# A change to a kernel

A Trainium2 kernel in raw Bass for eight cores. Each change is traced through the code before it is run; then its result is given, and at the end why.

## The inputs

From the reference program:

~~~python
kernel_name = 'mk_audio_tower_d1_tok_audfeat256_r4_fd2af5'
~~~

The reference program's inputs, by name, type and shape, before any split over the cores:

~~~text
x: float32 [32, 750, 64]
L0_tok_w: float32 [5, 1, 64]
L0_tok_b: float32 [64]
L0_tok_gamma: float32 [64]
L0_tok_beta: float32 [64]
L0_tok_alpha: float32 [64]
L0_attn_f_in_w: float32 [256, 64]
L0_attn_f_conv_w: float32 [128, 4]
L0_attn_f_conv_b: float32 [128]
L0_attn_f_xproj_w: float32 [48, 128]
L0_attn_f_dt_w: float32 [128, 16]
L0_attn_f_dt_b: float32 [128]
L0_attn_f_A_log: float32 [128, 16]
L0_attn_f_D: float32 [128]
L0_attn_f_out_w: float32 [64, 128]
L0_attn_b_in_w: float32 [256, 64]
L0_attn_b_conv_w: float32 [128, 4]
L0_attn_b_conv_b: float32 [128]
L0_attn_b_xproj_w: float32 [48, 128]
L0_attn_b_dt_w: float32 [128, 16]
L0_attn_b_dt_b: float32 [128]
L0_attn_b_A_log: float32 [128, 16]
L0_attn_b_D: float32 [128]
L0_attn_b_out_w: float32 [64, 128]
L0_ffn_gate_w: float32 [64, 8]
L0_ffn_gate_b: float32 [8]
L0_ffn_W1: float32 [8, 64, 128]
L0_ffn_b1: float32 [8, 128]
L0_ffn_W2: float32 [8, 128, 64]
L0_ffn_b2: float32 [8, 64]
~~~

## The kernel

This version passes the check below. Parts that the changes do not touch are left out, as marked.

~~~python
from contextlib import ExitStack
import concourse.bass as bass
from concourse import mybir
ALU = mybir.AluOpType
ACT = mybir.ActivationFunctionType
AX = mybir.AxisListType
F32 = mybir.dt.float32
P = 128
CORES = 8
ALL_CLIPS, TOKENS, CH = 32, 375, 64
CLIPS = ALL_CLIPS // CORES
PAIRS = CLIPS // 2
T = TOKENS
TAPS = 5
DIN, NSTATE, RANK, CTAPS = 128, 16, 16, 4
PAD = CTAPS - 1
SHIFT = CTAPS // 2
TP = T + SHIFT
ND, NN = 32, 4
DG, NG = DIN // ND, NSTATE // NN
UNITS = 2 * CLIPS
RING = 4
STEPS = UNITS * DG
EXPERTS, HID = 8, 128
CHUNKS, CT = 3, 125
ST_SLOTS = 6
PAIR, EPAIRS = 2, EXPERTS // 2
AHEAD, DEC_SLOTS = 4, 5
FIRST_TAP, LATER_TAPS = (1, 0, 1), ((0, 1, 0), (2, 1, 1), (3, 0, 2), (4, 1, 2))
LOG_MARGIN = 2.0 ** -23
HALF_ROOT = 0.5 ** 0.5
NATURAL, SILU, GELU = "natural_log_exp_and_others", "silu_and_others", "gelu_and_others"
COLS = {}
for _name, _n in (("tok_w", TAPS), ("tok_b", 1), ("gamma", 1), ("beta", 1), ("alpha", 1), ("conv_b", 2), ("dt_b", 2),
                  ("D", 2), ("a_log", 2 * DG * NG), ("b1", EXPERTS), ("eps_clip", 1), ("eps_ln", 1), ("one", 1), ("minus_margin", 1)):
    COLS[_name] = (sum(n for _, n in COLS.values()), _n)
NCOLS = sum(n for _, n in COLS.values())
SHAPES = {
# ... lines 39 to 44 left out
GROUPS = ((0, 1), (1, 1), (2, 2), (4, 2), (6, 2))
AWAITED = 2
GROUP_OF = {first + i: m for m, (first, count) in enumerate(GROUPS) for i in range(count)}
def hid(c, first, last):
    return [("hid", c, e) for e in range(first, last)]
def warm(first, last):
    return [("warm", i) for i in range(first, last)]
BEFORE = {
    'pe': [('warm', 0), ('warm', 1), ('warm', 2), ('wdt',), ('warm', 3), ('warm', 4), ('warm', 5), ('warm', 6), ('warm', 7),
        ('warm', 8), ('mean', 0), ('warm', 9), ('gvar', 0), ('warm', 10), ('warm', 11), ('warm', 12), ('warm', 13),
        ('warm', 14), ('cen', 0), ('cen', 1), ('warm', 15), ('warm', 16), ('var', 0), ('var', 1), ('x', 0), ('x', 1),
        ('x', 2), ('x', 3), ('dt', 0), ('bc', 0), ('dt', 1), ('bc', 1), ('du', 0), ('du', 1), ('mean', 1), ('gvar', 1),
        ('spread', 0), ('warm', 17), ('spread', 1), ('warm', 18), ('spread', 2), ('dt', 2), ('warm', 19), ('warm', 20),
        ('warm', 21), ('spread', 3), ('dt', 3), ('warm', 22)],
    'act': [('conv', 0), ('wdt',), ('conv', 1), ('gvar', 0), ('cen', 0), ('cen', 1), ('var', 0), ('var', 1), ('x', 0),
        ('x', 1), ('x', 2), ('x', 3), ('dt', 0), ('softplus', 0), ('dt', 1), ('softplus', 1), ('gvar', 1), ('half wo',),
        ('spread', 0), ('spread', 1), ('spread', 2), ('dt', 2), ('spread', 3), ('dt', 3), ('cen', 2), ('cen', 3),
        ('softplus', 2), ('bc', 2)],
    'pool': [('series', 2), ('excess', 2)],
    'dve': [('conv', 0), ('mean', 0), ('prelu', 0), ('un', 0), ('un', 1), ('conv', 1), ('bc', 0), ('delta', 0), ('du', 0),
        ('delta', 1), ('bc', 1), ('mean', 1)],
}
BESIDE = {
    'pe': {
        1: [('cen', 2), ('bc', 2), ('cen', 3), ('warm', 24), ('var', 2), ('warm', 25), ('bc', 3)],
        3: [('warm', 23), ('var', 3)],
        5: [('z', 0), ('z', 1), ('z', 2)],
        6: [('sum', 0), ('z', 3), ('x', 4), ('x', 5), ('z', 4)],
        7: [('x', 6), ('x', 7), ('z', 5), ('z', 6), ('z', 7)],
        9: [('sum', 1)],
        10: [('dt', 4), ('dt', 5), ('bc', 4), ('bc', 5), ('out', 0)],
        12: [('ecen', 0), ('dt', 6), ('evar', 0)],
        13: [('dt', 7), ('sum', 2), ('bc', 6)],
        15: [('logit', 0)],
        17: [('bc', 7), ('hid', 0, 0), ('sum', 3)],
# ... lines 80 to 85 left out
        24: [('cwt', 0), ('hid', 1, 1), ('sum', 5), ('base', 0), ('hid', 1, 2)],
        26: [('hid', 1, 3), ('hid', 1, 4), ('hid', 1, 5), ('hid', 1, 6), ('out', 2)],
        27: [('hid', 1, 7), ('ecen', 2), ('exp', 1, 0)],
        29: [('sum', 6), ('cwt', 1), ('evar', 2), ('exp', 1, 1), ('exp', 1, 2), ('exp', 1, 3), ('logit', 2)],
        31: [('hid', 2, 0), ('hid', 2, 1), ('base', 1), ('hid', 2, 2), ('hid', 2, 3), ('hid', 2, 4), ('hid', 2, 5),
            ('hid', 2, 6), ('exp', 2, 0), ('exp', 2, 1), ('late warm', 0), ('hid', 2, 7), ('late warm', 1), ('sum', 7),
            ('cwt', 2), ('out', 3), ('late warm', 2), ('ecen', 3), ('exp', 2, 2), ('evar', 3), ('late warm', 3),
            ('exp', 2, 3), ('late base', 2), ('logit', 3), ('hid', 3, 0), ('hid', 3, 1), ('hid', 3, 2), ('hid', 3, 3),
            ('last exp', 0), ('late warm', 4), ('hid', 3, 4), ('hid', 3, 5), ('last exp', 1), ('hid', 3, 6), ('hid', 3, 7),
            ('last exp', 2), ('cwt', 3), ('last exp', 3), ('late base', 3), ('late warm', 5)],
    },
    'act': {
        0: [('relu', 2)],
        1: [('var', 2), ('bc', 3)],
        3: [('var', 3), ('z', 0), ('z', 1), ('z', 2)],
        4: [('z', 3), ('x', 4), ('x', 5), ('z', 4), ('x', 6), ('x', 7), ('z', 5), ('z', 6), ('z', 7)],
        6: [('dt', 4), ('dt', 5), ('bc', 4), ('softplus', 3), ('bc', 5)],
        7: [('add', 0)],
        10: [('ecen', 0), ('relu', 3), ('dt', 6), ('dt', 7), ('evar', 0)],
# ... lines 105 to 116 left out
    'dve': {
# ... lines 118 to 126 left out
        (22, 1): [('prod', 0, 0)],
        (22, 2): [('eun', 1)],
        (22, 3): [('prod', 0, 1), ('gate', 4)],
        (23, 1): [('prod', 0, 2)],
        (24, 0): [('prod', 0, 3)],
        (25, 3): [('result', 0)],
        (26, 0): [('gate', 5)],
        (29, 0): [('prod', 1, 0)],
        (29, 2): [('eun', 2)],
        (30, 0): [('prod', 1, 1), ('prod', 1, 2)],
        (30, 1): [('gate', 6), ('prod', 1, 3)],
        (31, 0): [('result', 1)],
        (31, 2): [('gating', 2)],
    },
    'pool': {
        0: [('total', 2)],
        3: [('du', 2)],
        10: [('series', 3), ('excess', 3), ('total', 3)],
        13: [('du', 3), ('series', 4), ('excess', 4)],
        15: [('total', 4)],
# ... lines 147 to 152 left out
AFTER = {
    'dve': [('prod', 2, 0), ('prod', 2, 1), ('gate', 7), ('prod', 2, 2), ('eun', 3), ('prod', 2, 3), ('gating', 3),
        ('result', 2), ('prod', 3, 0), ('prod', 3, 1), ('last sum', 0), ('prod', 3, 2), ('last sum', 1), ('last sum', 2),
        ('prod', 3, 3), ('last sum', 3), ('last sum', 4), ('last sum', 5)],
}
GATING_AT = {0: (68, 85), 1: (93, 111), 2: (121, 150)}
LAST_SUMS = 6
GATING_OPS = 16
GATING_EARLY = 13
BELOW_ALL = 3e38
JOB_KINDS = {"mean", "gvar", "cen", "var", "wdt", "x", "z", "dt", "bc", "spread", "out", "ecen", "evar", "logit", "cwt", "hid",
             "exp", "base"}
ORDER = BEFORE["pe"] + [e for s in range(STEPS) for e in BESIDE["pe"].get(s, [])] + AFTER.get("pe", [])
NUMBER = {job: i for i, job in enumerate(e for e in ORDER if e[0] in JOB_KINDS)}
def clip_and_direction(n):
    return divmod(n, 2)
def layouts(np, i):
    f = np.float32
    both = lambda a: np.concatenate([a, a], axis=0)
    arrays = {"x": i["x"].reshape(PAIRS, 2, TOKENS, 2, CH).transpose(0, 1, 4, 3, 2).reshape(PAIRS, P, 2, TOKENS)}
    cols = np.zeros((P, NCOLS), f)
    def put(name, value, k=0):
        value = np.asarray(value).reshape(P, -1)
        at = COLS[name][0] + k
        cols[:, at:at + value.shape[1]] = value
# ... lines 178 to 222 left out
    sum_n = np.zeros((P, ND), f)
    sum_n[row, d_of] = 1
# ... lines 225 to 231 left out
def build(nc, d, out, bc_dram, dl_dram):
    with ExitStack() as ctx:
        def sb(name, shape):
            return ctx.enter_context(nc.sbuf_tensor(name, shape, F32))
        def ps(name, shape):
            return ctx.enter_context(nc.psum_tensor(name, shape, F32))
        def sem(name):
            return ctx.enter_context(nc.semaphore(name))
# ... lines 240 to 248 left out
        skip = sb("skip", [P, 2, P])
        wdt = sb("wdt", [P, 2, DIN])
        decay = sb("decay", [P, 2, 2 * DG * NG])
        cen, sq, rstd = (sb(n, [P, 2, TP]) for n in ("cen", "sq", "rstd"))
        un = sb("un", [P, CLIPS, T + 2 * PAD])
        xs, sz = (sb(n, [P, UNITS, T]) for n in ("xs", "sz"))
        delta = sb("delta", [P, 2, T])
        du = sb("du", [P, RING, T])
        bc = sb("bc", [2 * NSTATE, 2, T])
# ... lines 258 to 261 left out
        states = sb("states", [P, ST_SLOTS, NG, T])
        yz = sb("yz", [P, 2, T])
        eun = sb("eun", [P, T])
        hidden = sb("hidden", [P, EXPERTS, T])
        logits, probs, candidate, second_choice = (
            sb(n, [CT, CHUNKS, EXPERTS]) for n in ("logits", "probs", "candidate", "second_choice"))
        weight = sb("weight", [CT, CLIPS, CHUNKS, EXPERTS])
        weight_t = sb("weight_t", [CHUNKS * EXPERTS, CT])
        prod = x_or_prod[0:CT].rearrange("p (e c n) -> p e c n", e=EXPERTS, c=CHUNKS)
        result = sb("result", [CT, 2, CHUNKS, CH])
        negative = eun
        ps_du = ps("ps_du", [P, 2, 512])
        ps_y = ps("ps_y", [P, 512])
        ps_b = ps("ps_b", [P, 3 * 512])
        ps_job = ps("ps_job", [P, 2, 512])
        spare = ps_b[0:CT, NG * T:NG * T + CHUNKS + EXPERTS + CHUNKS * EXPERTS]
        of_token = spare[:, 0:CHUNKS]
        rank = spare[:, CHUNKS:CHUNKS + EXPERTS].unsqueeze(1).to_broadcast([CT, CHUNKS, EXPERTS])
        first_choice = spare[:, CHUNKS + EXPERTS:].rearrange("p (c e) -> p c e", c=CHUNKS)
        loaded = {n: sem("in_" + n) for n in SHAPES}
        x_in = [sem(f"x_in{q}") for q in range(PAIRS)]
        x_zeroed = sem("x_zeroed")
        pads_zeroed = sem("pads_zeroed")
        weighted_last = sem("weighted_last")
        tap_added = [sem(f"tap_added{q}") for q in range(PAIRS)]
        stat_step = sem("stat_step")
        deviation_step = sem("deviation_step")
        clip_std_ready = sem("clip_std_ready")
        prelu_step = sem("prelu_step")
        prelu_done = sem("prelu_done")
        pool_weights = sem("pool_weights")
        act_decay = sem("act_decay")
        job_ready = sem("job_ready")
        job_taken = [sem("job_taken0"), sem("job_taken1")]
        sq_ready = sem("sq_ready")
        log_var_made = sem("log_var_made")
        rstd_ready = sem("rstd_ready")
        abs_ready = sem("abs_ready")
        exp_ready = sem("exp_ready")
        hsq_ready = sem("hsq_ready")
        log_made = sem("log_made")
        half_ready = sem("half_ready")
        series_ready = sem("series_ready")
# ... lines 305 to 310 left out
        du_ready = sem("du_ready")
        d_in = [sem("d_in0"), sem("d_in1")]
        b_in0 = sem("b_in0")
        bc_in = [sem("bc_in0"), sem("bc_in1")]
        du_rep = sem("du_rep")
        decay_ready = sem("decay_ready")
        drive_ready = sem("drive_ready")
        state_ready = sem("state_ready")
        weighted = sem("weighted")
        summed = sem("summed")
        gated = sem("gated")
        wo_halved = sem("wo_halved")
        esq_ready = sem("esq_ready")
        elog_var_made = sem("elog_var_made")
        erstd_ready = sem("erstd_ready")
        last_exp = sem("last_exp")
        last_weighed = sem("last_weighed")
        late_base = sem("late_base")
        late_result = sem("late_result")
        last_summed = sem("last_summed")
        gathered = sem("gathered")
        gating = sem("gating")
        exps_ready = sem("exps_ready")
        rank_placed = sem("rank_placed")
        stored = [sem("stored0"), sem("stored1")]
        def col(name, k=0):
            at = COLS[name][0] + k
            return w["cols"][:, at:at + 1]
        def bank(job):
            return ps_job[:, NUMBER[job] % 2]
        def late_bank(n):
            return ps_du[:, 0] if n == CLIPS - 2 else ps_y
        def wait_base(eng, n):
            if n < CLIPS - 2:
                wait_job(eng, ("base", n))
            else:
                eng.wait_ge(late_base, n - (CLIPS - 3))
        def wait_result(eng, n):
            if n < CLIPS - 2:
                wait_taken(eng, ("base", n))
            else:
                eng.wait_ge(late_result, 1)
        def wait_job(eng, job):
            eng.wait_ge(job_ready, NUMBER[job] + 1)
        def taken(job):
            return job_taken[NUMBER[job] % 2]
        def wait_taken(eng, job):
            eng.wait_ge(taken(job), NUMBER[job] // 2 + 1)
        def wait(eng, semaphore, count):
            if count > 0:
                eng.wait_ge(semaphore, count)
        def wait_loaded(eng, *names):
            for name in names:
                eng.wait_ge(loaded[name], 16)
        def wait_xs(eng, n):
            wait_taken(eng, ("x", n))
        def ring(m):
            first, count = GROUPS[m]
            return slice(first % RING, first % RING + count)
        def pieces(m):
            first, count = GROUPS[m]
            return slice(first % 2, first % 2 + count)
        def seg(r):
            return slice(1, T) if r == 0 else slice(0, T - 1)
        block = ctx.enter_context(nc.Block())
        @block.sync
        def _(sp):
            def load(name):
                sp.dma_start(w[name][:], d[name]).then_inc(loaded[name], 16)
            def write_bc(m):
                first, count = GROUPS[m]
                for n in range(first, first + count):
                    wait_taken(sp, ("bc", n))
                sp.dma_start(bc_dram[:, first:first + count], bc[:, pieces(m)]).then_inc(bc_out, 16)
            def write_delta(m):
                first, count = GROUPS[m]
                sp.wait_ge(dl_ready, m + 1)
                sp.dma_start(dl_dram[:, first:first + count], delta[:, pieces(m)]).then_inc(dl_out, 16)
            def read_delta(n):
                sp.wait_ge(dl_out, 16 * (GROUP_OF[n] + 1))
                wait(sp, decay_ready, DG * (n - 2))
                for k in range(NN):
                    sp.dma_start(drep[ND * k:ND * k + ND, n % 2], dl_dram[:, n].rearrange("(g d) t -> d g t", g=DG))\
                      .then_inc(d_in[n % 2], 16)
            def read_bc(n):
                sp.wait_ge(bc_out, 16 * (GROUP_OF[n] + 1))
                wait(sp, drive_ready, 2 * DG * (n - 1))
                wait(sp, weighted, DG * (n - 1))
                for parts, done in ((slice(0, 1), b_in0), (slice(1, 2), bc_in[0])) if n == 0 else ((slice(0, 2), bc_in[n % 2]),):
                    for k in range(NN):
                        src = bc_dram[NSTATE * parts.start + k:NSTATE * parts.stop:NN, n].unsqueeze(0)
                        sp.dma_start(bcrep[ND * k:ND * k + ND, n % 2, parts].rearrange("p a b t -> p (a b) t"),
                                     src.to_broadcast([ND, src.shape[1], T])).then_inc(done, 16)
            sp.dma_start(x[:, 0, :, 1:T + 1], d["x"][0]).then_inc(x_in[0], 16)
            for name in ("average", "wx", "conv_rep", "xdt", "dtw", "wbc", "ident"):
# ... lines 406 to 428 left out
            for at in range(2):
                sp.wait_ge(stored[at], 16 * (CLIPS // 2))
        @block.tensor
        def _(pe):
            def mm(*args, **kw):
                return pe.matmul(*args, skip_group_check=True, **kw)
            def run(products, ready):
                for i, (o, weight, moving) in enumerate(products):
                    m = mm(o, weight, moving, start=(i == 0), stop=(i == len(products) - 1))
                m.then_inc(ready, 1)
            def job(entry):
                kind = entry[0]
                n = entry[1] if len(entry) > 1 else 0
                if kind == "du":
                    replicate_du(n)
                    return
                if kind == "sum":
                    sum_states(n)
                    return
                if kind == "late warm":
                    pe.wait_ge(drive_ready, 2 * STEPS)
                    mm(ps_du[:, 1, 0:P], w["average"][:], w["average"][:], start=True, stop=True)
                    return
                if kind == "warm":
                    wait_loaded(pe, "average")
                    mm(ps_y[:, T:T + P], w["average"][:], w["average"][:], start=True, stop=True)
                    return
                if kind in ("late base", "last exp"):
                    last_clip(entry)
                    return
                to = bank(entry)
                if kind == "mean":
                    pe.wait_ge(stat_step, 2 * n + 2)
                    wait_loaded(pe, "average")
                    products = [(to[:, 0:1], w["average"][:], mean_var[:, n, 0:1])]
                elif kind == "gvar":
# ... lines 465 to 477 left out
                elif kind == "x":
                    c, r = clip_and_direction(n)
                    wait_taken(pe, ("var", c))
                    pe.wait_ge(pads_zeroed, 1)
                    pe.wait_ge(pool_weights, 2)
# ... lines 483 to 515 left out
                                 w["ident"][0:CT, 0:CT])]
                elif kind == "hid":
                    e = entry[2]
                    wait_taken(pe, ("evar", n))
                    wait_loaded(pe, "w1")
                    products = [(to[:, 0:T], w["w1"][:, e], eun[:])]
                elif kind == "exp":
                    wait_pair(n, entry[2])
                    products = None
                else:
                    wait_loaded(pe, "b2")
                    wait_taken(pe, ("cwt", n))
                    products = None
                wait(pe, taken(entry), NUMBER[entry] // 2)
                if products is not None:
                    run(products, job_ready)
                elif kind == "out":
                    rows = slice(CH * (n % 2), CH * (n % 2) + CH)
                    mm(to[rows, 0:T], w["ident"][rows, rows], h[rows, n // 2], start=True, stop=False)
                    pe.wait_ge(wo_halved, 1)
                    for r in range(2):
                        pe.wait_ge(gated, 2 * n + r + 1)
                        m = mm(to[rows, 0:T], w["wo"][:, r], yz[:, r], start=False, stop=(r == 1))
                    m.then_inc(job_ready, 1)
                elif kind == "cen":
                    for copy in range(2):
                        rows = slice(CH * copy, CH * copy + CH)
                        m = mm(to[rows, 0:TP], w["twin"][:, n % 2, rows], h_padded[:, n // 2, SHIFT * copy:SHIFT * copy + TP],
                               start=True, stop=True)
                    m.then_inc(job_ready, 1)
                elif kind == "wdt":
                    for r in range(2):
                        m = mm(to[:, DIN * r:DIN * r + DIN], w["xdt"][:, r], w["dtw"][:, r], start=True, stop=True)
                    m.then_inc(job_ready, 1)
                elif kind == "logit":
                    for ch in range(CHUNKS):
                        m = mm(to[0:CT, EXPERTS * ch:EXPERTS * ch + EXPERTS], eun[:, ch:T:CHUNKS], w["gate_w"][:],
                               start=True, stop=True)
                    m.then_inc(job_ready, 1)
                elif kind == "exp":
                    pair_outputs(to, entry[2]).then_inc(job_ready, 1)
                else:
                    start_base(to, n).then_inc(job_ready, 1)
            def wait_pair(n, pair):
                for e in range(PAIR * pair, PAIR * pair + PAIR):
                    wait_taken(pe, ("hid", n, e))
                wait_loaded(pe, "w2")
            def pair_outputs(to, pair):
                for i in range(PAIR):
                    for ch in range(CHUNKS):
                        at = (i * CHUNKS + ch) * CH
                        m = mm(to[0:CT, at:at + CH], hidden[:, PAIR * pair + i, ch:T:CHUNKS], w["w2"][:, PAIR * pair + i],
                               start=True, stop=True)
                return m
            def start_base(to, n):
                rows = slice(CH * (n % 2), CH * (n % 2) + CH)
                mm(to[0:CT, 0:CHUNKS * CH], weight_t[:], w["b2"][:], start=True, stop=False)
                for ch in range(CHUNKS):
                    m = mm(to[0:CT, CH * ch:CH * ch + CH], h[rows, n // 2, ch:T:CHUNKS], w["ident"][rows, rows],
                           start=False, stop=(ch == CHUNKS - 1))
                return m
            def last_clip(entry):
                n = CLIPS - 1
                if entry[0] == "last exp":
                    pair = entry[1]
                    wait_pair(n, pair)
                    if pair == 2:
                        pe.wait_ge(gating, GATING_OPS * (n + 1))
                    if pair >= 3:
                        pe.wait_ge(last_weighed, pair - 2)
                    pair_outputs(ps_b[:, 512 * (pair % 3):512 * (pair % 3) + 512], pair).then_inc(last_exp, 1)
                else:
                    n = entry[1]
                    wait_loaded(pe, "b2")
                    wait_taken(pe, ("cwt", n))
                    pe.wait_ge(drive_ready, 2 * STEPS)
                    start_base(late_bank(n), n).then_inc(late_base, 1)
            def replicate_du(step):
                n, g = divmod(step, DG)
                if step == 0:
                    wait_loaded(pe, "sel_d")
                pe.wait_ge(du_ready, GROUP_OF[n] + 1)
                wait(pe, drive_ready, 2 * (step - 1))
                mm(ps_du[:, step % 2, 0:T], w["sel_d"][:, g], du[:, n % RING], start=True, stop=True).then_inc(du_rep, 1)
            def sum_states(n):
                wait(pe, gated, n)
                mm(ps_y[:, 0:T], skip[:, n % 2], xs[:, n], start=True, stop=False)
                if n == UNITS - 1:
                    pe.wait_ge(weighted_last, 1)
                pe.wait_ge(weighted, DG * n + DG)
                for k in range(NG):
                    for g in range(DG):
                        m = mm(ps_y[ND * g:ND * g + ND, 0:T], w["sum_n"][:], states[:, (DG * n + g) % ST_SLOTS, k],
                               start=False, stop=(k == NG - 1))
                m.then_inc(summed, DG)
            for entry in BEFORE["pe"]:
                job(entry)
            wait_loaded(pe, "sum_n")
            pe.wait_ge(pool_weights, 4)
            for step in range(STEPS):
                if 0 < step < STEPS - 1:
                    replicate_du(step + 1)
                for entry in BESIDE["pe"].get(step, []):
                    job(entry)
# ... lines 620 to 622 left out
        def _(act):
            loaded_table = [None]
            def table(name):
                if loaded_table[0] != name:
                    act.preload_act_table_set(name)
                    loaded_table[0] = name
            def take(job, to, func=ACT.Copy, **kw):
                wait_job(act, job)
                rows, columns = to.shape
                act.activation(to, bank(job)[0:rows, 0:columns], func, **kw).then_inc(taken(job), 1)
            def beside(entry):
                kind = entry[0]
# ... lines 635 to 647 left out
                elif kind == "gvar":
                    table(NATURAL)
                    wait_job(act, entry)
                    act.activation(log_var[:, n:n + 1], bank(entry)[:, 0:1], ACT.Ln, bias=col("eps_clip")).then_inc(taken(entry), 1)
                    wait_taken(act, entry)
                    act.activation(scale[:, n:n + 1], log_var[:, n:n + 1], ACT.Exp, scale=-0.5).then_inc(clip_std_ready, 1)
                elif kind == "wdt":
                    wait_job(act, entry)
                    act.activation(wdt[:].rearrange("p a b -> p (a b)"), bank(entry)[:, 0:2 * DIN], ACT.Copy)\
                       .then_inc(taken(entry), 1)
                elif kind == "cen":
                    wait_job(act, entry)
                    if n > 1:
                        wait_taken(act, ("var", n - 2))
                    act.activation(sq[:, n % 2], bank(entry)[:, 0:TP], ACT.Square).then_inc(sq_ready, 1)
                    take(entry, cen[:, n % 2])
                elif kind == "var":
# ... lines 665 to 670 left out
                elif kind == "dt":
                    wait_job(act, entry)
                    wait(act, dl_ready, GROUP_OF[n] if GROUP_OF[n] >= AWAITED else 0)
                    act.activation(exp_part[:, n % 2], bank(entry)[:, 0:T], ACT.Abs, bias=col("dt_b", n % 2)).then_inc(abs_ready, 1)
                    if GROUP_OF[n] >= AWAITED:
                        take(entry, positive_part[:, n % 2], ACT.Relu, bias=col("dt_b", n % 2))
# ... lines 677 to 744 left out
            def decays(step):
                n, g = divmod(step, DG)
                r = n % 2
                act.wait_ge(d_in[n % 2], 16 * NN * (n // 2 + n % 2))
                wait(act, state_ready, 2 * (step - DEC_SLOTS + 1))
                table(NATURAL)
                for k in range(NG):
                    at = (r * DG + g) * NG + k
                    ins = act.activation(dec[:, step % DEC_SLOTS, k * T + 1:k * T + T], drep[:, n % 2, g, seg(r)], ACT.Exp,
                                         scale=decay[:, 1, at:at + 1])
                ins.then_inc(decay_ready, 1)
# ... lines 756 to 771 left out
        def _(v):
            def beside(entry):
# ... lines 774 to 794 left out
                elif kind == "prelu":
                    one = slice(n, n + 1)
                    v.wait_ge(clip_std_ready, n + 1)
                    wait_taken(v, ("mean", n))
                    v.tensor_scalar(scale[:, one], scale[:, one], col("gamma"), None, ALU.mult).then_inc(prelu_step, 1)
                    v.wait_ge(prelu_step, 4 * n + 1)
                    v.scalar_tensor_tensor(shift[:, one], clip_mean[:, one], scale[:, one], col("beta"), ALU.mult, ALU.subtract)\
# ... lines 802 to 805 left out
                    v.wait_ge(prelu_step, 4 * n + 3)
                    v.tensor_scalar(negative[:], h[:, n], 0.0, col("alpha"), ALU.min, ALU.mult).then_inc(prelu_step, 1)
                    v.wait_ge(prelu_step, 4 * n + 4)
                    v.scalar_tensor_tensor(h[:, n], h[:, n], 0.0, negative[:], ALU.max, ALU.add).then_inc(prelu_done, 1)
                elif kind == "un":
                    v.wait_ge(rstd_ready, n + 1)
                    v.tensor_tensor(un[:, n, PAD - SHIFT:PAD + T], cen[:, n % 2], bank(("var", n))[:, 0:TP], ALU.mult)\
                     .then_inc(taken(("var", n)), 1)
                elif kind == "delta":
                    at = pieces(n)
                    v.wait_ge(abs_ready, n + 1)
                    v.tensor_scalar(positive_part[:, at], bank(("dt", n))[:, 0:T].unsqueeze(1), col("dt_b", n), 0.0, ALU.add, ALU.max)\
                     .then_inc(taken(("dt", n)), 1)
                    v.wait_ge(exp_ready, n + 1)
                    v.tensor_scalar(series[:, at], exp_part[:, at], -0.5, 1.0, ALU.mult, ALU.add).then_inc(half_ready, 1)
                    v.wait_ge(half_ready, n + 1)
                    v.tensor_tensor(series[:, at], exp_part[:, at], series[:, at], ALU.mult).then_inc(series_ready, 1)
                    v.wait_ge(log_made, n + 1)
                    v.wait_ge(series_ready, n + 1)
# ... lines 825 to 828 left out
                elif kind == "du":
                    wait_xs(v, n)
                    v.wait_ge(dl_ready, n + 1)
                    v.tensor_tensor(du[:, ring(n)], delta[:, pieces(n)], xs[:, n:n + 1], ALU.mult).then_inc(du_ready, 1)
                elif kind == "bc":
                    wait_job(v, entry)
                    v.tensor_copy(bc[:, n % 2], bank(entry)[0:2 * NSTATE, 0:T]).then_inc(taken(entry), 1)
                elif kind == "eun":
                    v.wait_ge(erstd_ready, n + 1)
                    if n:
                        wait_job(v, ("hid", n - 1, EXPERTS - 1))
                    v.tensor_tensor(eun[:], cen[:, 0, 0:T], bank(("evar", n))[:, 0:T], ALU.mult).then_inc(taken(("evar", n)), 1)
                elif kind == "prod":
                    pair = entry[2]
                    if n < CLIPS - 1:
                        job = ("exp", n, pair)
                        wait_job(v, job)
                        outputs = bank(job)
                    else:
# ... lines 848 to 853 left out
                    ins = v.tensor_tensor(prod[:, experts],
                                          outputs[0:CT, 0:PAIR * CHUNKS * CH].rearrange("p (e c n) -> p e c n", e=PAIR, c=CHUNKS),
                                          weight[:, n, :, experts].rearrange("p c e -> p e c").unsqueeze(3)
                                          .to_broadcast([CT, PAIR, CHUNKS, CH]), ALU.mult)
                    ins.then_inc(taken(job) if n < CLIPS - 1 else last_weighed, 1)
                elif kind == "result":
                    wait_base(v, n)
                    v.wait_ge(gathered, 3 * n + 3)
                    wait(v, stored[n % 2], 16 * (n // 2))
                    early = n < CLIPS - 2
                    v.tensor_tensor(result[:, n % 2], token_rows(bank(("base", n)) if early else late_bank(n)), prod[:, 0], ALU.add)\
                     .then_inc(taken(("base", n)) if early else late_result, 1)
                elif kind == "last sum":
                    to = result[:, (CLIPS - 1) % 2]
                    if n == 3:
                        wait_base(v, CLIPS - 1)
                        wait(v, stored[(CLIPS - 1) % 2], 16 * ((CLIPS - 1) // 2))
                    v.wait_ge(last_weighed, min(n + 2, EPAIRS) if n < 2 else EPAIRS - 1 if n < 4 else EPAIRS)
                    wait(v, last_summed, n)
                    o, a, b = ((prod[:, 0:2], prod[:, 0:2], prod[:, 2:4]), (prod[:, 0:2], prod[:, 0:2], prod[:, 4:6]),
                               (prod[:, 0], prod[:, 0], prod[:, 1]), (to, token_rows(ps_y), prod[:, 0]),
                               (to, to, prod[:, 6]), (to, to, prod[:, 7]))[n]
                    v.tensor_tensor(o, a, b, ALU.add).then_inc(last_summed, 1)
                elif kind == "gate":
                    gate(n)
                elif kind == "gating":
                    for i in range(next_op[n], GATING_OPS + 1):
                        gating_op(n, i)
            def token_rows(tile):
                return tile[0:CT, 0:CHUNKS * CH].rearrange("p (c n) -> p c n", c=CHUNKS)
            next_op = [0] * CLIPS
            def gating_op(c, i):
# ... lines 886 to 891 left out
                if i == 0:
# ... lines 893 to 895 left out
                    v.tensor_tensor(logits[:], bank(("logit", c))[0:CT, 0:CHUNKS * EXPERTS].rearrange("p (a b) -> p a b", a=CHUNKS),
                                    w["gate_b"][:], ALU.add).then_inc(taken(("logit", c)), 1)
                    return
                if i == GATING_EARLY:
# ... lines 900 to 925 left out
            def between(step, point):
                for entry in BESIDE["dve"].get((step, point), []):
                    beside(entry)
                place = 4 * step + point
                for c, (first, then) in GATING_AT.items():
                    for i in range(next_op[c], GATING_OPS + 1):
                        if place == (first + i if i < GATING_EARLY else then + i - GATING_EARLY):
                            gating_op(c, i)
            def scan(step):
# ... lines 935 to 944 left out
                for i in range(2):
                    wait(v, state_ready, 2 * step - 1 + i)
                    part = slice(i * half, i * half + half)
                    v.tensor_tensor(ps_b[:, part].rearrange("p (a b) -> p a b", b=T),
                                    ps_du[:, step % 2, 0:T].unsqueeze(1).to_broadcast([P, NG // 2, T]),
                                    bcrep[:, n % 2, 0, NG // 2 * i:NG // 2 * i + NG // 2], ALU.mult).then_inc(drive_ready, 1)
                    between(step, i)
                if n == 0:
                    wait_taken(v, ("spread", g))
                else:
                    v.wait_ge(decay_ready, step - DG + 1)
                wait(v, summed, step - ST_SLOTS + 1)
                for i in range(2):
                    v.wait_ge(drive_ready, 2 * step + 1 + i)
                    part = slice(i * half, i * half + half)
                    order = slice(None) if r == 0 else slice(None, None, -1)
                    v.tensor_tensor_scan(states[:, step % ST_SLOTS].rearrange(flat)[:, part][:, order],
                                         dec[:, step % DEC_SLOTS, r + i * half:r + i * half + half][:, order],
                                         ps_b[:, part][:, order], 0.0, ALU.mult, ALU.add).then_inc(state_ready, 1)
                    between(step, 2 + i)
            def gate(n):
                c, r = clip_and_direction(n)
                v.wait_ge(summed, DG * n + DG)
                wait_taken(v, ("z", n))
                if c:
                    wait_job(v, ("out", c - 1))
                v.tensor_tensor(yz[:, r], ps_y[:, 0:T], sz[:, n], ALU.mult).then_inc(gated, 1)
            v.memset(dec[:, :, 0:NG * T + 1:T], 0.0)
            v.memset(un[:, :, 0:PAD - SHIFT], 0.0)
            v.memset(un[:, :, PAD + T:], 0.0)
            v.memset(h_padded[:, :, 0:SHIFT], 0.0)
            v.memset(h_padded[:, :, SHIFT + T:], 0.0).then_inc(pads_zeroed, 1)
            wait_loaded(v, "cols")
            for entry in BEFORE["dve"][:3]:
                beside(entry)
            wait_loaded(v, "rank")
# ... lines 981 to 993 left out
        def _(g):
            def beside(entry):
                kind = entry[0]
                n = entry[1] if len(entry) > 1 else 0
                if kind == "gather":
                    _, c, i = entry
                    if i == 0:
                        for pair in range(EPAIRS):
                            wait_taken(g, ("exp", c, pair))
                    wait(g, gathered, 3 * c + i)
                    half = EXPERTS >> (i + 1)
                    g.tensor_tensor(prod[:, 0:half], prod[:, 0:half], prod[:, half:2 * half], ALU.add).then_inc(gathered, 1)
                    return
                at = pieces(n)
# ... lines 1008 to 1020 left out
                else:
# ... lines 1022 to 1025 left out
                    if first >= RING:
                        g.wait_ge(du_rep, DG * (first + count - RING))
                    g.tensor_tensor(du[:, ring(n)], delta[:, at], xs[:, first:first + count], ALU.mult).then_inc(du_ready, 1)
            def weight_states(step):
                n = step // DG
                part = slice(0, NG if step < STEPS - 1 else NG // 2)
                g.wait_ge(bc_in[n % 2], 16 * NN * (n // 2 + 1))
                g.wait_ge(state_ready, 2 * step + (2 if step < STEPS - 1 else 1))
                g.tensor_tensor(states[:, step % ST_SLOTS, part], states[:, step % ST_SLOTS, part], bcrep[:, n % 2, 1, part], ALU.mult)\
                 .then_inc(weighted, 1)
# ... lines 1036 to 1041 left out
            for r in range(2):
                g.tensor_scalar(skip[:, r], w["ident"][:], col("D", r), None, ALU.mult).then_inc(pool_weights, 1)
            g.wait_ge(act_decay, 1)
            g.tensor_scalar(decay[:, 1], decay[:, 0], -1.0, None, ALU.mult).then_inc(pool_weights, 1)
            for entry in BEFORE.get("pool", []):
                beside(entry)
# ... lines 1048 to 1051 left out
def kernel(**inputs):
# ... lines 1053 to 1058 left out
    d = {n: nc.dram_tensor("in_" + n, a.shape, F32, kind="ExternalInput").ap() for n, a in per_core[0].items()}
    out = nc.dram_tensor("out", (CLIPS, TOKENS, CH), F32, kind="ExternalOutput").ap()
    bc_dram = nc.dram_tensor("bc_scratch", (2 * NSTATE, UNITS, TOKENS), F32, kind="Internal").ap()
    dl_dram = nc.dram_tensor("delta_scratch", (DIN, UNITS, TOKENS), F32, kind="Internal").ap()
# ... lines 1063 to 1067 left out
~~~

## The check

Each version is built for the chip and then run in the instruction-level simulator with its race detector on. The run must end, and the outputs must be finite and agree with the reference within bounds. A version can fail by a data race, a semaphore race, a deadlock, NaN or inf, wrong values, a read of memory that it has not written, or a refusal by the build. The simulator fills memory that was never written with NaN and refuses most reads of bytes that still belong to an earlier tile. The race detector takes semaphore waits and drains, with what follows from them, as order. Queue order serves between TensorE's matmuls and transposes, except in the row-tile case below; on another engine it does not order a compute instruction's write after an earlier compute instruction's read, whatever the distance. It also counts as data races, when nothing orders them, two engines on one PSUM bank and 32-partition quadrant, reads included; two matmuls from different row tiles of one tiling mode into one bank and quadrant; and two Pool instructions in which different Q7 cores both read or both write the same 16 partitions, the cores being counted from each operand's start partition. A wait on an engine's compute instruction covers its earlier compute instructions. Most reads of SBUF or PSUM bytes last written under another tensor's name are refused, padding included.

## Change 1, to the kernel above

~~~diff
--- before.py
+++ after.py
@@ -26,6 +26,7 @@
 ST_SLOTS = 6
 PAIR, EPAIRS = 2, EXPERTS // 2
 AHEAD, DEC_SLOTS = 4, 5
+BANKS = 3
 FIRST_TAP, LATER_TAPS = (1, 0, 1), ((0, 1, 0), (2, 1, 1), (3, 0, 2), (4, 1, 2))
 LOG_MARGIN = 2.0 ** -23
 HALF_ROOT = 0.5 ** 0.5
@@ -54,8 +55,8 @@
         ('warm', 8), ('mean', 0), ('warm', 9), ('gvar', 0), ('warm', 10), ('warm', 11), ('warm', 12), ('warm', 13),
         ('warm', 14), ('cen', 0), ('cen', 1), ('warm', 15), ('warm', 16), ('var', 0), ('var', 1), ('x', 0), ('x', 1),
         ('x', 2), ('x', 3), ('dt', 0), ('bc', 0), ('dt', 1), ('bc', 1), ('du', 0), ('du', 1), ('mean', 1), ('gvar', 1),
-        ('spread', 0), ('warm', 17), ('spread', 1), ('warm', 18), ('spread', 2), ('dt', 2), ('warm', 19), ('warm', 20),
-        ('warm', 21), ('spread', 3), ('dt', 3), ('warm', 22)],
+        ('spread', 0), ('spread', 1), ('spread', 2), ('dt', 2),
+        ('spread', 3), ('dt', 3), ],
     'act': [('conv', 0), ('wdt',), ('conv', 1), ('gvar', 0), ('cen', 0), ('cen', 1), ('var', 0), ('var', 1), ('x', 0),
         ('x', 1), ('x', 2), ('x', 3), ('dt', 0), ('softplus', 0), ('dt', 1), ('softplus', 1), ('gvar', 1), ('half wo',),
         ('spread', 0), ('spread', 1), ('spread', 2), ('dt', 2), ('spread', 3), ('dt', 3), ('cen', 2), ('cen', 3),
@@ -66,8 +67,8 @@
 }
 BESIDE = {
     'pe': {
-        1: [('cen', 2), ('bc', 2), ('cen', 3), ('warm', 24), ('var', 2), ('warm', 25), ('bc', 3)],
-        3: [('warm', 23), ('var', 3)],
+        1: [('cen', 2), ('bc', 2), ('cen', 3), ('var', 2), ('bc', 3)],
+        3: [('var', 3)],
         5: [('z', 0), ('z', 1), ('z', 2)],
         6: [('sum', 0), ('z', 3), ('x', 4), ('x', 5), ('z', 4)],
         7: [('x', 6), ('x', 7), ('z', 5), ('z', 6), ('z', 7)],
@@ -92,7 +93,7 @@
             ('cwt', 2), ('out', 3), ('late warm', 2), ('ecen', 3), ('exp', 2, 2), ('evar', 3), ('late warm', 3),
             ('exp', 2, 3), ('late base', 2), ('logit', 3), ('hid', 3, 0), ('hid', 3, 1), ('hid', 3, 2), ('hid', 3, 3),
             ('last exp', 0), ('late warm', 4), ('hid', 3, 4), ('hid', 3, 5), ('last exp', 1), ('hid', 3, 6), ('hid', 3, 7),
-            ('last exp', 2), ('cwt', 3), ('last exp', 3), ('late base', 3), ('late warm', 5)],
+            ('last exp', 2), ('cwt', 3), ('last exp', 3), ('late base', 3), ],
     },
     'act': {
         0: [('relu', 2)],
@@ -133,8 +134,8 @@
         (26, 0): [('gate', 5)],
         (29, 0): [('prod', 1, 0)],
         (29, 2): [('eun', 2)],
-        (30, 0): [('prod', 1, 1), ('prod', 1, 2)],
-        (30, 1): [('gate', 6), ('prod', 1, 3)],
+        (30, 0): [('gate', 6), ('prod', 1, 1), ('prod', 1, 2)],
+        (30, 1): [('prod', 1, 3)],
         (31, 0): [('result', 1)],
         (31, 2): [('gating', 2)],
     },
@@ -161,7 +162,7 @@
 GATING_EARLY = 13
 BELOW_ALL = 3e38
 JOB_KINDS = {"mean", "gvar", "cen", "var", "wdt", "x", "z", "dt", "bc", "spread", "out", "ecen", "evar", "logit", "cwt", "hid",
-             "exp", "base"}
+             "exp", "base", "sum"}
 ORDER = BEFORE["pe"] + [e for s in range(STEPS) for e in BESIDE["pe"].get(s, [])] + AFTER.get("pe", [])
 NUMBER = {job: i for i, job in enumerate(e for e in ORDER if e[0] in JOB_KINDS)}
 def clip_and_direction(n):
@@ -271,9 +272,8 @@
         result = sb("result", [CT, 2, CHUNKS, CH])
         negative = eun
         ps_du = ps("ps_du", [P, 2, 512])
-        ps_y = ps("ps_y", [P, 512])
         ps_b = ps("ps_b", [P, 3 * 512])
-        ps_job = ps("ps_job", [P, 2, 512])
+        ps_job = ps("ps_job", [P, BANKS, 512])
         spare = ps_b[0:CT, NG * T:NG * T + CHUNKS + EXPERTS + CHUNKS * EXPERTS]
         of_token = spare[:, 0:CHUNKS]
         rank = spare[:, CHUNKS:CHUNKS + EXPERTS].unsqueeze(1).to_broadcast([CT, CHUNKS, EXPERTS])
@@ -292,7 +292,7 @@
         pool_weights = sem("pool_weights")
         act_decay = sem("act_decay")
         job_ready = sem("job_ready")
-        job_taken = [sem("job_taken0"), sem("job_taken1")]
+        job_taken = [sem(f"job_taken{b}") for b in range(BANKS)]
         sq_ready = sem("sq_ready")
         log_var_made = sem("log_var_made")
         rstd_ready = sem("rstd_ready")
@@ -317,8 +317,6 @@
         drive_ready = sem("drive_ready")
         state_ready = sem("state_ready")
         weighted = sem("weighted")
-        summed = sem("summed")
-        gated = sem("gated")
         wo_halved = sem("wo_halved")
         esq_ready = sem("esq_ready")
         elog_var_made = sem("elog_var_made")
@@ -337,9 +335,9 @@
             at = COLS[name][0] + k
             return w["cols"][:, at:at + 1]
         def bank(job):
-            return ps_job[:, NUMBER[job] % 2]
+            return ps_job[:, NUMBER[job] % BANKS]
         def late_bank(n):
-            return ps_du[:, 0] if n == CLIPS - 2 else ps_y
+            return ps_du[:, n - (CLIPS - 2)]
         def wait_base(eng, n):
             if n < CLIPS - 2:
                 wait_job(eng, ("base", n))
@@ -353,9 +351,9 @@
         def wait_job(eng, job):
             eng.wait_ge(job_ready, NUMBER[job] + 1)
         def taken(job):
-            return job_taken[NUMBER[job] % 2]
+            return job_taken[NUMBER[job] % BANKS]
         def wait_taken(eng, job):
-            eng.wait_ge(taken(job), NUMBER[job] // 2 + 1)
+            eng.wait_ge(taken(job), NUMBER[job] // BANKS + 1)
         def wait(eng, semaphore, count):
             if count > 0:
                 eng.wait_ge(semaphore, count)
@@ -442,16 +440,13 @@
                 if kind == "du":
                     replicate_du(n)
                     return
-                if kind == "sum":
-                    sum_states(n)
-                    return
                 if kind == "late warm":
                     pe.wait_ge(drive_ready, 2 * STEPS)
                     mm(ps_du[:, 1, 0:P], w["average"][:], w["average"][:], start=True, stop=True)
                     return
                 if kind == "warm":
                     wait_loaded(pe, "average")
-                    mm(ps_y[:, T:T + P], w["average"][:], w["average"][:], start=True, stop=True)
+                    mm(ps_b[:, 0:P], w["average"][:], w["average"][:], start=True, stop=True)
                     return
                 if kind in ("late base", "last exp"):
                     last_clip(entry)
@@ -522,11 +517,13 @@
                 elif kind == "exp":
                     wait_pair(n, entry[2])
                     products = None
+                elif kind == "sum":
+                    products = None
                 else:
                     wait_loaded(pe, "b2")
                     wait_taken(pe, ("cwt", n))
                     products = None
-                wait(pe, taken(entry), NUMBER[entry] // 2)
+                wait(pe, taken(entry), NUMBER[entry] // BANKS)
                 if products is not None:
                     run(products, job_ready)
                 elif kind == "out":
@@ -534,7 +531,7 @@
                     mm(to[rows, 0:T], w["ident"][rows, rows], h[rows, n // 2], start=True, stop=False)
                     pe.wait_ge(wo_halved, 1)
                     for r in range(2):
-                        pe.wait_ge(gated, 2 * n + r + 1)
+                        wait_taken(pe, ("sum", 2 * n + r))
                         m = mm(to[rows, 0:T], w["wo"][:, r], yz[:, r], start=False, stop=(r == 1))
                     m.then_inc(job_ready, 1)
                 elif kind == "cen":
@@ -554,6 +551,8 @@
                     m.then_inc(job_ready, 1)
                 elif kind == "exp":
                     pair_outputs(to, entry[2]).then_inc(job_ready, 1)
+                elif kind == "sum":
+                    sum_states(to, n)
                 else:
                     start_base(to, n).then_inc(job_ready, 1)
             def wait_pair(n, pair):
@@ -597,17 +596,16 @@
                 pe.wait_ge(du_ready, GROUP_OF[n] + 1)
                 wait(pe, drive_ready, 2 * (step - 1))
                 mm(ps_du[:, step % 2, 0:T], w["sel_d"][:, g], du[:, n % RING], start=True, stop=True).then_inc(du_rep, 1)
-            def sum_states(n):
-                wait(pe, gated, n)
-                mm(ps_y[:, 0:T], skip[:, n % 2], xs[:, n], start=True, stop=False)
+            def sum_states(to, n):
+                mm(to[:, 0:T], skip[:, n % 2], xs[:, n], start=True, stop=False)
                 if n == UNITS - 1:
                     pe.wait_ge(weighted_last, 1)
                 pe.wait_ge(weighted, DG * n + DG)
                 for k in range(NG):
                     for g in range(DG):
-                        m = mm(ps_y[ND * g:ND * g + ND, 0:T], w["sum_n"][:], states[:, (DG * n + g) % ST_SLOTS, k],
+                        m = mm(to[ND * g:ND * g + ND, 0:T], w["sum_n"][:], states[:, (DG * n + g) % ST_SLOTS, k],
                                start=False, stop=(k == NG - 1))
-                m.then_inc(summed, DG)
+                m.then_inc(job_ready, 1)
             for entry in BEFORE["pe"]:
                 job(entry)
             wait_loaded(pe, "sum_n")
@@ -871,7 +869,7 @@
                     v.wait_ge(last_weighed, min(n + 2, EPAIRS) if n < 2 else EPAIRS - 1 if n < 4 else EPAIRS)
                     wait(v, last_summed, n)
                     o, a, b = ((prod[:, 0:2], prod[:, 0:2], prod[:, 2:4]), (prod[:, 0:2], prod[:, 0:2], prod[:, 4:6]),
-                               (prod[:, 0], prod[:, 0], prod[:, 1]), (to, token_rows(ps_y), prod[:, 0]),
+                               (prod[:, 0], prod[:, 0], prod[:, 1]), (to, token_rows(late_bank(CLIPS - 1)), prod[:, 0]),
                                (to, to, prod[:, 6]), (to, to, prod[:, 7]))[n]
                     v.tensor_tensor(o, a, b, ALU.add).then_inc(last_summed, 1)
                 elif kind == "gate":
@@ -953,7 +951,8 @@
                     wait_taken(v, ("spread", g))
                 else:
                     v.wait_ge(decay_ready, step - DG + 1)
-                wait(v, summed, step - ST_SLOTS + 1)
+                if step >= ST_SLOTS:
+                    wait_job(v, ("sum", (step - ST_SLOTS) // DG))
                 for i in range(2):
                     v.wait_ge(drive_ready, 2 * step + 1 + i)
                     part = slice(i * half, i * half + half)
@@ -964,11 +963,11 @@
                     between(step, 2 + i)
             def gate(n):
                 c, r = clip_and_direction(n)
-                v.wait_ge(summed, DG * n + DG)
+                wait_job(v, ("sum", n))
                 wait_taken(v, ("z", n))
                 if c:
                     wait_job(v, ("out", c - 1))
-                v.tensor_tensor(yz[:, r], ps_y[:, 0:T], sz[:, n], ALU.mult).then_inc(gated, 1)
+                v.tensor_tensor(yz[:, r], bank(("sum", n))[:, 0:T], sz[:, n], ALU.mult).then_inc(taken(("sum", n)), 1)
             v.memset(dec[:, :, 0:NG * T + 1:T], 0.0)
             v.memset(un[:, :, 0:PAD - SHIFT], 0.0)
             v.memset(un[:, :, PAD + T:], 0.0)
~~~

### Trace

1. The diff, hunk by hunk.
 - `BANKS = 3` is added.
 - `BEFORE['pe']` loses warms 17 to 22; steps 1 and 3 lose warms 23 to 25; step 31 loses `('late warm', 5)`.
 - On DVE `('gate', 6)` moves from (30, 1) to the head of (30, 0).
 - `"sum"` joins `JOB_KINDS`, so `NUMBER` shifts.
 - `ps_y` goes and `ps_job` grows to three banks.
 - `job_taken` becomes three semaphores; `summed` and `gated` go.
 - `bank`, `taken`, `wait_taken` and the PE free-bank wait use `BANKS`.
 - `late_bank(n)` becomes `ps_du[:, n - (CLIPS - 2)]`.
 - Warms write `ps_b[:, 0:P]`.
 - `out` waits on the taking of sums; `sum_states` writes a job bank and increments `job_ready`.
 - Last sum 3, the scan's state-slot wait and `gate` are rewritten to match.

2. PSUM space. `ps_du` has 2 banks of 512 fp32, `ps_b` 3 and `ps_job` 3: exactly 8. The Trainium skill's PSUM page gives 8 banks of 2 KiB. It fits, with every job in one bank.

3. Can a warm hit `ps_b` while DVE uses it? The surviving warms are 0 to 16, and warm 16 precedes `('du', 0)` in the PE order. DVE's first drive reads `ps_du[:, 0, 0:T]`, produced by `.then_inc(du_rep, 1)`. The scan's first wait is among omitted lines, but the drive needs that increment, and a wait on it covers the earlier PE warms. The `spare` region starts at column 1500, in bank 2, while a warm touches bank 0. Warms 17 to 25, which would have met the drives, are gone.

4. `late_bank`. Clip 2 takes `ps_du[:, 0]` and clip 3 `ps_du[:, 1]`. Late warms also write `ps_du[:, 1]`; the last one left, number 4, precedes `('late base', 3)` on PE and contracts all 128 rows. `pe.wait_ge(drive_ready, 2 * STEPS)` keeps both after the last drive's read. DVE reads bank 1 in last sum 3 after `wait_base(v, CLIPS - 1)`, that is `late_base` >= 2. No PE write to the bank follows, since late warm 5 is removed. `result` for clip 2 reads bank 0. No collision is left here.

5. Semaphore counts. A job numbered k uses semaphore k % 3; its taker raises it to k // 3 + 1. PE starts k only after `wait(pe, taken(entry), NUMBER[entry] // BANKS)`, so increments on one semaphore are ordered even when ACT takes k and DVE takes k + 3. Each sum adds one increment to `job_ready`, by `m.then_inc(job_ready, 1)`, and one to its taken semaphore, in `gate`. Both formulas count that. Each sum appears once in the printed lists.

6. Is the state ring still guarded? Before, step s waited `summed >= s - 5`, with sums adding four. Step 6 needed sum 0, step 9 sum 0, step 10 sum 1, step 31 sum 6. Now `(step - ST_SLOTS) // DG` gives 0, 0, 1 and 6. Same waits.

7. Are yz and the sum bank ordered? `gate` waits `wait_job(v, ("sum", n))`, reads that bank and increments its taken semaphore. `out` waits `wait_taken(pe, ("sum", 2 * n + r))` before reading yz. Reuse of yz still waits `wait_job(v, ("out", c - 1))`. The first sum matmul covers all 128 partitions with `start=True`; later ones accumulate at 32g. Closed.

8. Does looser bank reuse expose a buffer? With no sum among the preceding three jobs, a job now waits for the third older rather than the second. Where that once gave slack, the printed buffers have their own waits: cen and sq by `wait_taken(act, ("var", n - 2))`, eun by `wait_job(v, ("hid", n - 1, EXPERTS - 1))`, exp_part by `dl_ready`. `hidden` and `weight_t` are rewritten only after a newer PE job that follows their old readers in the PE queue. The omitted parts of beside are not judged.

9. Can a sum block on a bank? A sum at position j waits for j - 3. The job just before it waited, in the old numbering, for two jobs earlier, which is that same j - 3. Sum 2 shows it: ecen 0, dt 6, evar 0, dt 7, sum 2. Old dt 7 already needed dt 6 taken. The genuinely new wait is that the third job after a sum needs its gate.

10. Hand run of those waits.
 - Sum 0: z 3, x 4, then x 5 waits gate 0, whose DVE place is in an omitted line. PE has issued du product 7 by then, so DVE can finish step 7 without more PE work; whether gate 0 is that early is not printed.
 - Sum 1: dt 4, dt 5, then bc 4 at step 10 waits gate 1; out 0 there already needed gate 1 before.
 - Sum 2: bc 6, logit 0, then bc 7 at step 17; old sum 3 at step 17 needed gate 2 anyway.
 - Sum 5: base 0, hid 1 2, then hid 1 3 at PE step 26. Gate 5 stands at (26, 0), which needs du product 26, issued at PE step 25. No cycle.
 - Sums 3 and 4: their neighbours on PE lie in omitted lines. Gate 4 at (22, 3) follows prod 0 1, so its safety rests on an order not shown.

11. Sum 6: cwt 1, evar 2, then exp 1 1 waits gate 6. DVE's prod 1 1 at (30, 0) waits exp 1 1. With the old place of gate 6 that would be a cycle; the new list `[('gate', 6), ('prod', 1, 1), ('prod', 1, 2)]` breaks it. Exp 1 3 needs evar 2 taken by eun 2 at (29, 2), earlier on DVE. Logit 2 needs exp 1 1 taken, at (30, 0), before DVE needs du product 31.

12. Tail. Sum 7 needs exp 2 0 taken, and prod 2 0 is first. Cwt 2 needs prod 2 1, ahead of gate 7. Ecen 3 needs gate 7, whose sum is already issued. Exp 2 2 needs cwt 2; evar 3 needs out 3; exp 2 3 needs ecen 3. Logit 3 needs prod 2 2 and eun 3, both before gating 3. Hid 3 1 needs prod 2 3; hid 3 2 needs the first gating op. DVE's order prod 2 2, eun 3, prod 2 3, gating 3 matches.

13. Weighing. No printed line leads to a race or an illegal operand. The riskiest new access is a sum holding a rotating bank until its gate; at its tightest printed place it is closed by gate 6 standing before prod 1 1. The remaining doubt is a deadlock around gates 0, 3 and 4, on omitted lines. The forecast is that this version passes.

Verdict before the run: it passes the check (chance of passing: 76 in 100).

### Result

The version passed the check.

## Why change 1 passed

A near version deadlocked:

~~~text
DeadlockException: Deadlock detected!
simulate(): machine quiescent with 30 timeline(s) still parked — deadlock:
  Core 0: PE waits for ACT, ACT waits for PE.
  Core 0: PE is stuck at I-849 (Matmult, kernel.py:432): job_taken1 (Sem135) is 29 and must be >= 30. ACT I-1592 (Activation, kernel.py:630) would add 1, but comes 11 instructions after I-1576, where ACT is stuck; 11 more instructions would add to it.
  Core 0: ACT is stuck at I-1576 (Activation, kernel.py:630): job_ready (Sem133) is 91 and must be >= 96. PE I-854 (Matmult, kernel.py:432) would add 1, but comes 5 instructions after I-849, where PE is stuck; 31 more instructions would add to it.
[cut]
~~~

From that version to this one:

~~~diff
--- before.py
+++ after.py
@@ -135,6 +135,6 @@
         (29, 0): [('prod', 1, 0)],
         (29, 2): [('eun', 2)],
-        (30, 0): [('prod', 1, 1), ('prod', 1, 2)],
-        (30, 1): [('gate', 6), ('prod', 1, 3)],
+        (30, 0): [('gate', 6), ('prod', 1, 1), ('prod', 1, 2)],
+        (30, 1): [('prod', 1, 3)],
         (31, 0): [('result', 1)],
         (31, 2): [('gating', 2)],
~~~

The riskiest point is the third job after a sum. With three banks and `"sum"` numbered as a job, PE holds that job at `wait(pe, taken(entry), NUMBER[entry] // BANKS)` until the sum's gate has read its bank. After sum 6 come cwt 1, evar 2 and `('exp', 1, 1)`, so exp 1 1 needs gate 6. The line `(30, 0): [('gate', 6), ('prod', 1, 1), ('prod', 1, 2)]` runs that gate before DVE waits for exp 1 1.

The near version put `('prod', 1, 1)` first. Its message fits: `job_ready` at 91 means jobs 0 to 90 are done, and 1 + 31 remaining increments match the 32 printed jobs from exp 1 1 on. So PE is stuck starting job 91, exp 1 1, which needs `job_taken1` at 30. The value 29 covers jobs 1, 4, ..., 85; the missing one is job 88, sum 6, taken only by gate 6 on DVE.

The message names ACT as a later adder, and ACT's own wait for 96 is hid 2 0. The DVE line is not in the printed part, so DVE standing at prod 1 1 is likely, from the code. The deciding rule, from the code: a bank's taker must not stand behind, on its own engine, a wait for the job that reuses that bank.

On a chip. No chip run of this version is shown, and a pass in the simulator leaves that open.

The trace in hindsight. The forecast was right. Step 11 decided it: the old place of gate 6 closes a cycle through exp 1 1, which is what the near run shows.

Step 5 is false in "Each sum appears once in the printed lists": seven of the eight are printed; sum 4 is in left-out lines, as step 10 half admits.

Step 10 left gates 0, 3 and 4 open on omitted lines; the pass settles that none of them deadlocks in the simulator. Step 12 did not walk base 1, which needs logit 2 taken, nor hid 2 4, which needs result 1 at (31, 0); both close.

To carry over. When a kind of work joins a rotating pool of banks, find the job that reuses each of its banks and check that, on the engine that frees the bank, the freeing instruction stands before any wait for that job. In a deadlock message, recount the semaphore to find the missing increment, since the named adder may only be a later one.
